# A change to a kernel

A Trainium2 kernel in raw Bass. Each change is traced through the code before it is run; then its result is given, and at the end why.

## The inputs

From the reference program:

~~~python
kernel_name = 'mk_decoder_postln_d2_seqx_r8_881eb0'
~~~

The reference program's inputs, by name, type and shape:

~~~text
x: float32 [4, 512, 128]
ctx_1024: float32 [4, 77, 128]
L0_attn_w_q: float32 [16, 128, 64]
L0_attn_w_k: float32 [16, 128, 64]
L0_attn_w_v: float32 [16, 128, 64]
L0_attn_w_o: float32 [1024, 128]
L0_xattn_wq: float32 [128, 128]
L0_xattn_bq: float32 [128]
L0_xattn_wk: float32 [128, 128]
L0_xattn_bk: float32 [128]
L0_xattn_wv: float32 [128, 128]
L0_xattn_bv: float32 [128]
L0_xattn_wo: float32 [128, 128]
L0_xattn_bo: float32 [128]
L0_ffn_auxfree_bias: float32 [8]
L0_ffn_router_w: float32 [8, 128]
L0_ffn_w1: float32 [8, 128, 128]
L0_ffn_w2: float32 [8, 128, 128]
L1_attn_W_q: float32 [128, 128]
L1_attn_b_q: float32 [128]
L1_attn_W_k: float32 [128, 128]
L1_attn_b_k: float32 [128]
L1_attn_W_v: float32 [128, 128]
L1_attn_b_v: float32 [128]
L1_attn_W_o: float32 [128, 128]
L1_attn_b_o: float32 [128]
L1_xattn_Wq: float32 [128, 1024]
L1_xattn_Wkv: float32 [128, 2048]
L1_xattn_Wo: float32 [1024, 128]
L1_xattn_ln1_w: float32 [128]
L1_xattn_ln1_b: float32 [128]
L1_xattn_ln2_w: float32 [128]
L1_xattn_ln2_b: float32 [128]
L1_ffn_up: float32 [8, 256, 128]
L1_ffn_gate: float32 [8, 256, 128]
L1_ffn_down: float32 [8, 128, 256]
L1_ffn_router: float32 [8, 128]
L1_ffn_w_up_s: float32 [256, 128]
L1_ffn_w_gate_s: float32 [256, 128]
L1_ffn_w_down_s: float32 [128, 256]
~~~

## The kernel

This version passes the check below. Parts that the changes do not touch are left out, as marked.

~~~python
import math
from contextlib import ExitStack
import concourse.bass as bass
from concourse import mybir
F32 = mybir.dt.float32
F32R = mybir.dt.float32r
U32 = mybir.dt.uint32
ALU = mybir.AluOpType
ACT = mybir.ActivationFunctionType
AX = mybir.AxisListType.X
P = 128
BATCH = 4
T = 512
TT = T // P
CTX = 77
HEADS = 16
DH = 64
INNER = HEADS * DH
NC = INNER // P
DB = P // HEADS
EXP = 8
HID = 256
KEYS = T + CTX
KPAD = 592
CTX_K = KPAD - T
PAIRS = HEADS // 2
SLOTS = 5
TILES = HEADS * TT
CPAD = CTX + 1
EPS = 1e-5
TH = T // HEADS
PER_BATCH = {
# ... lines 33 to 49 left out
    "fold_D": HEADS, "resid_D": 1, "zero_D": 1, "qkv_D": 3, "qk32_D": 2, "hi_D": 2, "lo_D": 2, "scratch0_D": 64, "scratch1_D": 64,
    "qk0_D": 48, "qk1_D": 48, "qk2_D": 48, "qk3_D": 48, "score_D": TILES, "negmax_D": TILES, "prob_D": TILES, "mask_D": HEADS,
    "dsum_D": HEADS, "rec_D": 4, "w_D": 3, "v_D": 1, "r_D": 3, "r_last_D": 1, "spread_D": 2, "ov_D": 2, "proj_D": 1,
    "resid_E": 1, "xt_F": 1, "x32_F": 1, "gate_F": 2 * EXP + 2, "gated_F": 2 * EXP + 2, "var_F": 2, "rstd_F": 2, "xn_F": TT,
    "route_F": 1, "up_F": 2 * EXP + 2, "silu_F": 2 * EXP + 2, "h_F": 2 * EXP + 2, "down_F": EXP + 1, "acc_F": EXP + 1,
}
def build(nc, a):
    with ExitStack() as ctx:
        def sb(name, shape, dt=F32):
            return ctx.enter_context(nc.sbuf_tensor(name, shape, dt))
        def sem(name):
            return ctx.enter_context(nc.semaphore(name))
        signals = []
        def sig(name):
            signals.append(sem(name))
            return signals[-1]
        def sigs(tag, names):
            return {n: sig(f"{n}_{tag}") for n in names.split()}
        ps = ctx.enter_context(nc.psum_tensor("ps", [P, 8, 512], F32))
        pair = [ps[:, 2 * i:2 * i + 2, :].rearrange("p b c -> p (b c)") for i in range(3)]
        OB, YB = ps[:, 6, :], ps[:, 7, :]
# ... lines 71 to 82 left out
        x_in, c_in, cz, cT = sb("x_in", [P, TT, P]), sb("c_in", [P, P]), sb("cz", [P, P]), sb("cT", [P, CTX])
        x0, x1, res, x6 = (sb(n, [P, TT, P]) for n in ("x0", "x1", "res", "x6"))
        keyh, keyl, key32 = sb("keyh", [P, KPAD], F32R), sb("keyl", [P, KPAD], F32R), sb("key32", [P, KPAD])
        xh, xl = keyh[:, 0:T], keyl[:, 0:T]
        stats, mv, veps, rstd = sb("stats", [P, TT, 6]), sb("mv", [P, TT, 2]), sb("veps", [P, TT]), sb("rstd", [P, TT])
        mv6, veps6, rstd6 = sb("mv6", [P, TT, 2]), sb("veps6", [P, TT]), sb("rstd6", [P, TT])
        veps5, rstd5 = sb("veps5", [P, TT]), sb("rstd5", [P, TT])
        negm, sums, rec, diag = (sb(n, [P, TILES]) for n in ("negm", "sums", "rec", "diag"))
        minus_max, ctx_max = sb("minus_max", [P, TT, 2, DH]), sb("ctx_max", [P, 2, TT])
        over_sum = sb("over_sum", [P, T])
# ... lines 93 to 100 left out
        AW, RW = 15872, 4 * HEADS * P
        arena, arena_r = sb("arena", [P, AW]), sb("arena_r", [P, RW], F32R)
        def parts(base, *widths):
            at, out = 0, []
            for w in widths:
                out.append(base[:, at:at + w])
                at += w
            assert at <= base.shape[1], at
            return out
# ... lines 110 to 115 left out
        V = V.rearrange("p (k n) -> p k n", k=5)
        ZT = rest[0:NC - 1] + [res[:].rearrange("p t d -> p (t d)")]
# ... lines 118 to 124 left out
        kb = [v.rearrange("p (h j) -> p h j", h=HEADS) for v in (kb_h, kb_l)]
        k32, khB, klB = parts(x0[:].rearrange("p t d -> p (t d)"), CTX, CTX, CTX)
        q32, aoT, xb, *pb = parts(arena, *[T] * 3, *[8 * CTX] * 4, *[8 * P] * 2)
        pb, pbtf = pb[0:4], pb[4:6]
        pb = [v.rearrange("p (h j) -> p h j", h=8) for v in pb]
        pbt = [v.rearrange("p (h q) -> p h q", h=8) for v in pbtf]
        QW = HEADS * P
# ... lines 132 to 136 left out
        ht = [v.rearrange("p (c t) -> p c t", c=2) for v in (h0, h1)]
        silu = [silu0, silu1]
        ex, dg, rr = [ex0, ex1], [v.rearrange("p (i q) -> p i q", i=4) for v in (dg0, dg1)], rr.rearrange("p (i t) -> p i t", i=4)
        q_scratch = [nc.dram_tensor(f"q_scratch{n}", [2, DB, quarters, HEADS, P], F32, kind="Internal").ap()
                     for n, quarters in enumerate((1, 3))]
        k_scratch = [nc.dram_tensor(f"k_scratch{n}", [2, DB, quarters, 4, HEADS, TH], F32, kind="Internal").ap()
                     for n, quarters in enumerate((1, 3))]
        w_scratch = nc.dram_tensor("w_scratch", [2, P, 6 * INNER], F32, kind="Internal").ap()
        def weights_spread(u):
            shape = [P, 4, 4, TH]
            out = rr[:, :, P * u:P * u + P].rearrange("p i (e t) -> p i e t", e=4)
            w = diag[:, 16 * u:16 * u + 16].rearrange("p (e i) -> p i e", i=4)
            return out, w[:, :, :, None].to_broadcast(shape), tok_eye[:][:, None, None, :].to_broadcast(shape)
        first_x_in, first_in, plain_in, w_hi, w_lo = sem("first_x_in"), sem("first_in"), sem("plain_weights_in"), sem("weights_hi"), sem("weights_lo")
        split_in = {n: sem(n + "_in") for n in split_to}
        const_ok, kept_A, kept_E = sem("constants_set"), sem("split_weights_kept_A"), sem("split_weights_kept_E")
        last_stored = sem("last_out_stored")
        loaded, stored = sig("batch_loaded"), sig("out_stored")
        vstep = sig("vector_step")
        var_ok, rstd_ok, xn_ok = sig("variance_ready"), sig("rstd_ready"), sig("x_ready")
        x32_ok = sig("xT_copied")
        xt_mm, xh_ok, xl_ok = sig("xT_product"), sig("xT_hi"), sig("xT_lo")
        key_ok = sig("keys_scaled")
        att_in, next_in = sig("attention_weights_in"), sig("next_weights_in")
        idx_ok = sig("router_logits_copied")
        next_x, x_split, x_split_hi = sig("next_x_loaded"), sig("next_x_split"), sig("next_x_hi")
        PAIR = "qk_mm qk_hi qk_lo max negmax mt mrow score prob padd pv z sum recip norm proj"
        att = {"A": sigs("A", PAIR), "E": sigs("E", PAIR + " v_mm v_act v_dve ctx_mm ctx_hi ctx_lo cmax cneg negall resid")}
        next_head = sigs("next_A", "v_mm v_act qk_mm qk_hi qk_lo max negmax mt mrow")
        head_signals = [*next_head.values(), x_split, x_split_hi]
        BEGUN = {"A": (4, TT, 1), "E": (0, 0, 0)}
        B_ = sigs("B", "kv ksplit kb v vzero vm q_mm q score sub prob rec norm tr pt pv aot resid proj")
        C_ = sigs("C", "route gin gexp up act down acc")
        D_ = sigs("D", "fold resid zero qkv qk32 hi lo scratch0 scratch1 qk0 qk1 qk2 qk3 score negmax prob mask dsum rec w v r r_last spread ov proj")
        F_ = sigs("F", "xt x32 route gate up silu gated h down acc var rstd xn")
        expert_signals = [*F_.values(), idx_ok]
        split_loads = [(raw[i], a[n]) for i, n in enumerate(split_to)]
        small = ("wkB", "wvB")
        first_loads = [(head_mask[:], a["head_mask"]), (bkB[:], a["bkB"]), (bqB[:], a["bqB"]), (bD[:], a["bD"]), (lnE[:], a["lnE"]),
                       (ident[:], a["ident"]), (tok_eye[:], a["tok_eye"]), (expert_no[:], a["expert_no"])]
        first_loads += [(t[:], a[n].partition_broadcast(P)) for n, t in rows_w.items()]
        first_loads += [(plain_w[n][:], a[n]) for n in small]
        plain_loads = [(t[:], a[n]) for n, t in plain_w.items() if n not in small] + [(spread[:], a["spread"]), (att_wo[:], a["woA"])]
        def batch_inputs(one):
            return [(x_in[:], a["x"][one]), (c_in[0:CTX], a["ctx"][one]), (cT[:], a["cT"][one])]
        first_loads += batch_inputs(0)
        PLAIN_IN = 16 * len(plain_loads)
        SLOTS_F = [TILES * k // (2 * EXP - 1) for k in range(2 * EXP - 1)]
        EARLY = 2 * EXP + 2 - len(SLOTS_F)
        batch = [0]
        def past(signal):
            shift = 1 if signal in head_signals else -1 if signal in expert_signals else 0
            return (batch[0] + shift) * PER_BATCH[signal.name]
        def normed(k):
            return 1 + TT * k
        def await_count(engine, signal, count):
            if count > 0:
                engine.wait_ge(signal, past(signal) + count)
        def half_normed(k, half):
            return 2 * k + half if k else 1
        ATTENTION_W, OTHER_W = list(split_to)[0:6], list(split_to)[6:]
        setup = ctx.enter_context(ExitStack())
        block = setup.enter_context(nc.Block())
        @block.sync
        def _(sp):
            for n, (dst, src), name in zip(range(len(split_loads)), split_loads, split_to):
                sp.dma_start(dst, src).then_inc(split_in[name], 16)
                if n == 2:
                    sp.dma_start(xT_in, a["xT"][0]).then_inc(first_x_in, 16)
            sp.wait_ge(w_lo, 3)
            sp.dma_start(w_scratch[1], kept).then_inc(kept_E, 16)
        @block.gpsimd
        def _(pool):
            nc.gpsimd.memset(neg_half[:], -0.5).then_inc(const_ok, 1)
            nc.gpsimd.memset(euler[:], math.e).then_inc(const_ok, 1)
        @block.scalar
        def _(act):
            for n, r in zip(ATTENTION_W, raw):
                act.wait_ge(split_in[n], 16)
                nc.scalar.mul(split_to[n][0], r, DH ** -0.5 if n in ("wqA", "wqE") else 1.0).then_inc(w_hi, 1)
        @block.vector
        def _(dve):
            nc.vector.memset(key32[:, KEYS:KPAD], 0.0).then_inc(const_ok, 1)
            nc.vector.memset(x1[:], 0.0).then_inc(const_ok, 1)
            nc.vector.memset(negm[:], 0.0).then_inc(const_ok, 1)
            nc.vector.memset(ones[:], 1.0).then_inc(const_ok, 1)
            nc.vector.memset(minus_max[:], 0.0).then_inc(const_ok, 1)
            nc.vector.memset(lift[:].bitcast(F32), 0.0).then_inc(const_ok, 1)
            for i, (n, r) in enumerate(zip(ATTENTION_W, raw)):
                h, l = split_to[n]
                dve.wait_ge(w_hi, i + 1)
                nc.vector.scalar_tensor_tensor(out=l, in0=r, scalar=DH ** -0.5 if i in (0, 3) else 1.0, in1=h.bitcast(F32),
                                               op0=ALU.mult, op1=ALU.subtract).then_inc(w_lo, 1)
            dve.wait_ge(const_ok, 8)
            for hh in range(2):
# ... lines 232 to 236 left out
        def _(sp):
            for dst, src in first_loads:
                sp.dma_start(dst, src).then_inc(first_in, 16)
            sp.dma_start(w_scratch[0], att_w[:].bitcast(F32)).then_inc(kept_A, 16)
            for dst, src in plain_loads:
                sp.dma_start(dst, src).then_inc(plain_in, 16)
# ... lines 243 to 245 left out
            def product(out, lhsT, rhs):
                (lh, ll), (rh, rl) = lhsT, rhs
                for n, (x, y) in enumerate(((lh, rh), (lh, rl), (ll, rh))):
                    ins = pe.matmul(out, x, y, start=n == 0, stop=n == 2, skip_group_check=True)
                return ins
            def project(w, p, bank):
                product(ps[:, bank, :], [x[:, P * p:P * p + P] for x in w], (xh, xl)).then_inc(h["qk_mm"], 1)
# ... lines 253 to 317 left out
        def _(sp):
            for b in range(BATCH):
# ... lines 320 to 326 left out
                for i in range(2):
                    sp.wait_ge(D_["hi"] if i == 0 else D_["lo"], past(D_["hi"] if i == 0 else D_["lo"]) + 1)
                    sp.dma_start(q_scratch[0][i].rearrange("x u c t -> c x u t"), qk_hl[i][:, 0:P]).then_inc(D_["scratch0"], 16)
                for i in range(2):
                    sp.wait_ge(D_["hi"] if i == 0 else D_["lo"], past(D_["hi"] if i == 0 else D_["lo"]) + 2)
                    sp.dma_start(k_scratch[0][i].rearrange("x u e c t -> c x (u e) t"), qk_hl[2 + i][:, 0:P]).then_inc(D_["scratch0"], 16)
                for i in range(2):
# ... lines 334 to 367 left out
        def _(pool):
            def inverse_roots(b, k, eps_var=veps, root=rstd):
                for half in range(2 if k else 1):
                    rows, t = (P, slice(2 * half, 2 * half + 2)) if k else (CTX, slice(0, 1))
                    pool.wait_ge(var_ok, past(var_ok) + half_normed(k, half))
                    nc.gpsimd.tensor_tensor(root[0:rows, t], eps_var[0:rows, t], neg_half[0:rows, t], ALU.pow).then_inc(rstd_ok, 1)
            def expert_inverse_roots():
                for half in range(2):
                    t = slice(2 * half, 2 * half + 2)
                    pool.wait_ge(F_["var"], past(F_["var"]) + half + 1)
                    nc.gpsimd.tensor_tensor(rstd6[:, t], veps6[:, t], neg_half[:, t], ALU.pow).then_inc(F_["rstd"], 1)
            def add_probs(s, nk, p):
                rows = [P] * TT + [CTX]
                for k in range(1, nk):
                    n = (nk - 1) * p + k - 1
                    first = pt[nk * p % SLOTS] if k == 1 else acc[p % 2]
                    pool.wait_ge(s["prob"], past(s["prob"]) + nk * p + k + 1)
                    if k >= 2:
                        pool.wait_ge(s["padd"], past(s["padd"]) + n)
                    elif p >= 2:
                        pool.wait_ge(s["sum"], past(s["sum"]) + p - 1)
                    r = rows[k]
                    nc.gpsimd.tensor_tensor(acc[p % 2][0:r], first[0:r], pt[(nk * p + k) % SLOTS][0:r], ALU.add).then_inc(s["padd"], 1)
            for b in range(BATCH):
# ... lines 392 to 419 left out
                pool.wait_ge(xn_ok, past(xn_ok) + normed(1))
                nc.gpsimd.tensor_tensor(xb.rearrange("p (t d) -> p t d", t=TT), x0[:], rows_w["boB"][:][:, None, :].to_broadcast([P, TT, P]),
                                        ALU.add).then_inc(B_["resid"], 1)
                for n in range(2 * TT):
# ... lines 424 to 432 left out
                pool.wait_ge(xn_ok, past(xn_ok) + normed(3))
                nc.gpsimd.tensor_tensor(xd.rearrange("p (t d) -> p t d", t=TT), x0[:],
                                        rows_w["boD"][:][:, None, :].to_broadcast([P, TT, P]), ALU.add).then_inc(D_["resid"], 1)
                for e in range(HEADS):
# ... lines 437 to 461 left out
        def _(pe):
            XT = (xh, xl)
# ... lines 464 to 467 left out
            def mm(out, lhsT, rhs, start=True, stop=True):
                return pe.matmul(out, lhsT, rhs, start=start, stop=stop, skip_group_check=True)
            def mm3(out, lhsT, rhs):
                (lh, ll), (rh, rl) = lhsT, rhs
                mm(out, lh, rh, stop=False)
                mm(out, lh, rl, start=False, stop=False)
                return mm(out, ll, rh, start=False)
            def cols(pieces, at):
                return [p[:, at] for p in pieces]
            def stay_warm(n, bank=0):
                for _ in range(n):
                    mm(ps[:, bank, :], split_w["wqB"][0][:], split_w["w1C"][0][:, 0:512])
            def transpose_x(b, k, src, idle, bank=0):
                stay_warm(idle, bank)
                for t in range(TT):
                    pe.wait_ge(xn_ok, past(xn_ok) + normed(k - 1) + t + 1)
                    ins = pe.transpose(YB[:, tok[t]], src[:, t], ident[:])
                ins.then_inc(xt_mm, 1)
            def one_value(h, nk, g, banks, split=True):
                k, half = divmod(g, 2)
                if g >= 4:
                    pe.wait_ge(h["v_act"] if g % 2 == 0 or not split else h["v_dve"], past(h["v_act"] if g % 2 == 0 or not split else h["v_dve"]) + (g - 3 if not split else (g - 4) // 2 + 1))
                mm3(ps[0:rows[k], banks[g % 4], :], cols((keyh, keyl), key[k]),
                    cols(wv, slice(512 * half, 512 * half + 512))).then_inc(h["v_mm"], 1)
            def head_project(h, w, p, bank):
                mm3(ps[:, bank, :], cols(w, slice(P * p, P * p + P)), XT).then_inc(h["qk_mm"], 1)
            def head_max(h, q):
                if q >= 1:
                    pe.wait_ge(h["negmax"], past(h["negmax"]) + q)
                for hh, r in enumerate(heads):
                    ins = mm(ps[:, 6 + hh, :], qh[0][r, tok[q]], kh[0][r, 0:T])
                ins.then_inc(h["max"], 1)
            def head_rows(h, bank):
                for q in range(TT):
                    ins = pe.transpose(ps[:, bank, tok[q]], minus_max[:, q].rearrange("p hh c -> p (hh c)"), ident[:])
                ins.then_inc(h["mt"], 1)
            def begin_attention(s, nk):
                pe.wait_ge(xl_ok, past(xl_ok) + 4)
                pe.wait_ge(att_in, past(att_in) + 32)
                for p in range(PAIRS):
                    half, at = divmod(p, PAIRS // 2)
                    ins = mm3(ps[:, 6 + half, CTX_K * at:CTX_K * at + CTX_K], cols(wk, slice(P * p, P * p + P)),
                              cols((keyh, keyl), slice(T, KPAD)))
                ins.then_inc(s["ctx_mm"], 1)
                head_project(s, wk, 0, 2)
                head_project(s, wq, 0, 3)
                one_value(s, nk, 0, (0, 1, 4, 5))
                one_value(s, nk, 1, (0, 1, 4, 5))
                pe.wait_ge(s["ctx_lo"], past(s["ctx_lo"]) + 1)
                pe.wait_ge(s["qk_hi"], past(s["qk_hi"]) + 2)
                for q in range(TT):
                    head_max(s, q)
                    one_value(s, nk, 2 * q + 2, (0, 1, 4, 5))
                    one_value(s, nk, 2 * q + 3, (0, 1, 4, 5))
                pe.wait_ge(s["qk_lo"], past(s["qk_lo"]) + 2)
                head_project(s, wk, 1, 2)
                head_project(s, wq, 1, 3)
                pe.wait_ge(s["v_act"], past(s["v_act"]) + nk)
                pe.wait_ge(s["v_dve"], past(s["v_dve"]) + nk)
                ctx_maxes(s, 0)
                pe.wait_ge(s["qk_lo"], past(s["qk_lo"]) + 4)
                pe.wait_ge(s["negall"], past(s["negall"]) + 1)
                head_rows(s, 3)
            def ctx_maxes(s, p):
                if p >= 1:
                    pe.wait_ge(s["qk_lo"], past(s["qk_lo"]) + 2 * p + 2)
                for q in range(TT):
                    for hh, r in enumerate(heads):
                        ins = mm(ps[:, 4 + hh, CPAD * q:CPAD * q + CPAD], qh[p % 3][r, tok[q]], ctx_kh[r, CTX_K * p:CTX_K * p + CPAD])
                ins.then_inc(s["cmax"], 1)
            def attention(b, stage, nk, beside=None):
# ... lines 539 to 541 left out
                def project_k(p):
                    await_count(pe, s["qk_lo"], 2 * p - 1 - qk0 if p > 2 else 0)
                    if nk > TT:
                        pe.wait_ge(s["cneg"], past(s["cneg"]) + p)
                    elif p <= 2:
                        pe.wait_ge(B_["v"], past(B_["v"]) + 1)
                    mm3(ps[:, 5, :], cols(wk, slice(P * p, P * p + P)), XT).then_inc(s["qk_mm"], 1)
                def project_q(p):
                    await_count(pe, s["qk_lo"], 2 * p - qk0 if p > 2 else 0)
                    mm3(ps[:, 4, :], cols(wq, slice(P * p, P * p + P)), XT).then_inc(s["qk_mm"], 1)
                def max_tile(p, q):
                    n = TT * p + q
                    if q == 0:
                        await_count(pe, s["qk_hi"], 2 * p + 2 - qk0)
                    await_count(pe, s["negmax"], n - max0)
                    for hh, r in enumerate(heads):
                        ins = mm(ps[:, 6 + hh, :], qh[p % 3][r, tok[q]], kh[p % 3][r, 0:T])
                    ins.then_inc(s["max"], 1)
                def max_rows(p):
                    pe.wait_ge(s["negmax"] if nk == TT else s["negall"], past(s["negmax"] if nk == TT else s["negall"]) + (TT * (p + 1) - max0 if nk == TT else p + 1))
                    if p >= 2:
                        pe.wait_ge(s["recip"], past(s["recip"]) + 2 * (p - 1))
                    for q in range(TT):
                        ins = pe.transpose(ps[:, 3, tok[q]], minus_max[:, q].rearrange("p hh c -> p (hh c)"), ident[:])
                    ins.then_inc(s["mt"], 1)
                def key_cols(main, ctx, p, k):
                    return main[p % 3][:, tok[k]] if k < TT else ctx[:, CTX_K * p:CTX_K * p + CTX]
                def score(p, k):
                    i, n = p % 3, rows[k]
# ... lines 571 to 583 left out
                def weigh(p, k):
                    pe.wait_ge(s["prob"], past(s["prob"]) + nk * p + k + 1)
                    if k == 0 and p >= 1:
                        pe.wait_ge(s["z"], past(s["z"]) + p)
                    for hh, r in enumerate(heads):
                        c = DH * (2 * p + hh)
                        ins = mm(ps[r, 2, :], V[0:rows[k], k, c:c + DH],
                                 pt[(nk * p + k) % SLOTS][0:rows[k], T * hh:T * hh + T], start=k == 0, stop=k == nk - 1)
                    ins.then_inc(s["pv"], 1)
                def total(p):
                    pe.wait_ge(s["padd"], past(s["padd"]) + (nk - 1) * (p + 1))
                    if p + 1 < PAIRS:
                        pe.wait_ge(s["mrow"], past(s["mrow"]) + p + 2 - row0)
                    elif begin_next:
                        pe.wait_ge(h["mrow"], past(h["mrow"]) + 1)
                    if p == PAIRS - 1:
                        pe.wait_ge(s["recip"], past(s["recip"]) + 2 * p)
                    for hh, r in enumerate(heads):
                        ins = mm(ps[r, 3, :], ones[:], acc[p % 2][:, T * hh:T * hh + T])
                    ins.then_inc(s["sum"], 1)
# ... lines 604 to 617 left out
                def next_projections(p):
                    if p == 0:
                        pe.wait_ge(next_in, past(next_in) + 16)
                        pe.wait_ge(x_split, past(x_split) + 1)
                        pe.wait_ge(s["qk_lo"], past(s["qk_lo"]) + 2 * PAIRS)
                        pe.wait_ge(s["cneg"], past(s["cneg"]) + PAIRS)
                    else:
                        pe.wait_ge(h["qk_lo"], past(h["qk_lo"]) + 2)
                    head_project(h, wk, p, 5)
                    head_project(h, wq, p, 4)
                def next_max(q):
                    if q == 0:
                        pe.wait_ge(h["qk_hi"], past(h["qk_hi"]) + 2)
                        pe.wait_ge(s["negmax"], past(s["negmax"]) + TT * PAIRS)
                    head_max(h, q)
# ... lines 633 to 686 left out
                for c in range(NC - 2):
                    project_chunk(c)
                for k in range(2 if nk == TT else 3, nk):
                    weigh(last, k)
                total(last)
# ... lines 692 to 695 left out
            def next_values():
                h = next_head
                pe.wait_ge(h["negmax"], past(h["negmax"]) + TT)
                pe.wait_ge(att["E"]["prob"], past(att["E"]["prob"]) + (TT + 1) * PAIRS)
                for g in range(2 * TT):
                    one_value(h, TT, g, (0, 1, 6, 7), split=False)
            def project(b, s, ready, srcT, w, out):
                pe.wait_ge(ready, past(ready) + 1)
                for t in range(TT):
                    ins = mm(out[:, tok[t]], srcT[:, tok[t]], w[:])
                ins.then_inc(s["proj"], 1)
            def small_heads_kv(b):
                if b:
                    pe.wait_ge(loaded, past(loaded))
                if b:
                    pe.wait_ge(att["E"]["resid"], past(att["E"]["resid"]))
                mm(ps[:, 4, 0:CTX], plain_w["wkB"][:], cT[:])
                mm(ps[0:CTX, 5, 0:P], cT[:], plain_w["wvB"][:]).then_inc(B_["kv"], 1)
            def small_heads(b):
                s = B_
                pe.wait_ge(xl_ok, past(xl_ok) + 1)
                mm3(ps[:, 7, :], cols(split_w["wqB"], slice(0, P)), XT).then_inc(s["q_mm"], 1)
                stay_warm(8)
                pe.wait_ge(s["kb"], past(s["kb"]) + 1)
                pe.wait_ge(s["vm"], past(s["vm"]) + 1)
                pe.wait_ge(s["q"], past(s["q"]) + 1)
                for n in range(2 * TT + 4):
# ... lines 723 to 731 left out
                    if m == 0:
                        stay_warm(8, 6)
                    if 0 <= m < 2 * TT:
                        pe.wait_ge(s["norm"], past(s["norm"]) + m + 1)
# ... lines 736 to 751 left out
            def route(s, w):
                for t in range(TT):
                    ins = mm(YB[:, EXP * t:EXP * t + EXP], key32[:, tok[t]], plain_w[w][:])
                ins.then_inc(s["route"], 1)
# ... lines 756 to 765 left out
                    if e >= 1:
                        d = e - 1
                        pe.wait_ge(s["act"], past(s["act"]) + e)
                        if d >= 3:
                            pe.wait_ge(s["acc"], past(s["acc"]) + d - 2)
                        for t in range(TT):
                            ins = mm(ps[:, 2 + d % 3, tok[t]], ht[d % 2][:, 0, tok[t]], plain_w["w2C"][:, d, :])
                        ins.then_inc(s["down"], 1)
                    if b and e == 4:
                        experts_xt()
            def experts_xt():
                if batch[0] < BATCH:
                    pe.wait_ge(xn_ok, past(xn_ok))
                for t in range(TT):
                    if batch[0] == BATCH:
                        pe.wait_ge(xn_ok, past(xn_ok) - TT + t + 1)
                    ins = pe.transpose(OB[:, tok[t]], x6[:, t], ident[:])
                ins.then_inc(F_["xt"], 1)
            def gate(j, bank):
                e, c = divmod(j, 2)
                mm(ps[:, bank, :], plain_w["gateF"][:, e, P * c:P * c + P], key32[:, 0:T]).then_inc(F_["gate"], 1)
            def up(j, bank):
                e, c = divmod(j, 2)
                mm(ps[:, bank, :], plain_w["upF"][:, e, P * c:P * c + P], key32[:, 0:T]).then_inc(F_["up"], 1)
            def down(d, bank):
                pe.wait_ge(F_["h"], past(F_["h"]) + 2 * d + 2)
                for t in range(TT):
                    for c in range(2):
                        ins = mm(ps[:, bank, tok[t]], ht[d % 2][:, c, tok[t]], plain_w["downF"][:, d, c, :], start=c == 0, stop=c == 1)
                ins.then_inc(F_["down"], 1)
            def gate_beside(j):
                pe.wait_ge(F_["gated"], past(F_["gated"]) + j)
                gate(j, 5)
            def up_beside(j):
                pe.wait_ge(F_["h"], past(F_["h"]) + j)
                up(j, 6)
            def down_beside(d):
                pe.wait_ge(F_["acc"], past(F_["acc"]) + d)
                down(d, 7)
            def diagonal_attention(b, experts):
                s = D_
                if experts:
                    pe.wait_ge(F_["x32"], past(F_["x32"]) + 1)
                    gate(0, 5)
                    up(0, 6)
                    route(F_, "rF")
                    pe.wait_ge(idx_ok, past(idx_ok) + 1)
                transpose_x(b, 3, x0, 0 if experts else 22)
                pe.wait_ge(xl_ok, past(xl_ok) + 3)
                for i in range(3):
                    mm3(ps[:, i, :], cols(split_w["wD"], slice(P * i, P * i + P)), XT).then_inc(s["qkv"], 1)
                if experts:
                    for j in range(1, EARLY):
                        gate_beside(j)
                        up_beside(j)
                        if j >= 3 and j % 2 == 1:
                            down_beside((j - 3) // 2)
                pe.wait_ge(s["v"], past(s["v"]) + 1)
                for n in range(TILES):
                    e, i = divmod(n, 4)
                    u = e // 4
                    if n % 16 == 0:
                        pe.wait_ge(s[f"qk{u}"], past(s[f"qk{u}"]) + 48)
                    if n >= 5:
                        pe.wait_ge(s["prob"], past(s["prob"]) + n - 4)
                    mm(ps[:, n % 5, :], ks[u % 2][:, e % 4, 4 * i:4 * i + 4, :].rearrange("p c t -> p (c t)"),
                       qs[u % 2][:, :, TH * (e % 4):TH * (e % 4) + TH]).then_inc(s["score"], 1)
                    if experts and n in SLOTS_F:
                        gate_beside(EARLY + SLOTS_F.index(n))
                    if experts and n - 1 in SLOTS_F:
                        up_beside(EARLY + SLOTS_F.index(n - 1))
                    if experts and n - 2 in SLOTS_F:
                        j = EARLY + SLOTS_F.index(n - 2)
                        if j % 2 == 1:
                            down_beside((j - 3) // 2)
                if experts:
                    down_beside(EXP)
                pe.wait_ge(s["prob"], past(s["prob"]) + TILES - 4)
                pe.wait_ge(s["r"], past(s["r"]) + 3)
                for u in range(TT):
                    if u == TT - 1:
                        pe.wait_ge(s["r_last"], past(s["r_last"]) + 1)
                    for i in range(4):
                        ins = mm(ps[:, 4 if u < TT - 1 else 0, tok[u]], spread[:, i, :], rr[:, i, tok[u]], start=i == 0, stop=i == 3)
                    if u >= TT - 2:
                        ins.then_inc(s["spread"], 1)
                for t in range(TT):
                    pe.wait_ge(s["ov"], past(s["ov"]) + (1 if t < TT - 1 else 2))
                    ins = mm(ps[:, 1, tok[t]], ovT[:, tok[t]], plain_w["woD"][:])
                ins.then_inc(s["proj"], 1)
                if experts:
                    pe.wait_ge(F_["acc"], past(F_["acc"]) + EXP + 1)
            def swiglu_experts():
                s = F_
                pe.wait_ge(s["x32"], past(s["x32"]) + 1)
                for j in range(2 * EXP + 4):
                    if j == 2:
                        route(s, "rF")
                    if j < 2 * EXP + 2:
                        if j >= 2:
                            pe.wait_ge(s["h"], past(s["h"]) + j - 1)
                        gate(j, 2 * (j % 2))
                        up(j, 2 * (j % 2) + 1)
                    if j >= 3 and j % 2 == 1:
                        d = (j - 3) // 2
                        if d >= 2:
                            pe.wait_ge(s["acc"], past(s["acc"]) + d - 1)
                        down(d, 4 + d % 2)
            for b in range(BATCH):
                batch[0] = b
                attention(b, "A", TT)
                transpose_x(b, 1, x0, 22)
                small_heads(b)
                transpose_x(b, 2, x1, 18)
                gelu_experts(b)
                diagonal_attention(b, b > 0)
                stay_warm(14, 5)
                pe.wait_ge(xn_ok, past(xn_ok) + normed(0))
                pe.transpose(OB[:, 0:CTX], cz[0:CTX, :], ident[0:CTX, 0:CTX]).then_inc(xt_mm, 1)
                transpose_x(b, 4, x0, 0, 5)
                begin_attention(att["E"], TT + 1)
                attention(b, "E", TT + 1, next_values)
            batch[0] = BATCH
            stay_warm(22)
            experts_xt()
            swiglu_experts()
        @block.scalar
        def _(act):
            rows = [P] * TT + [CTX]
            def x_hi(b, j, src=None):
                if src is None:
                    act.wait_ge(xt_mm, past(xt_mm) + j)
                    nc.scalar.copy(xh, YB).then_inc(xh_ok, 1)
                else:
                    nc.scalar.copy(keyh[:, 0:src.shape[1]], src).then_inc(xh_ok, 1)
            def head_hi(h, dst, bank, n):
                act.wait_ge(h["qk_mm"], past(h["qk_mm"]) + n)
                nc.scalar.copy(dst, ps[:, bank, :]).then_inc(h["qk_hi"], 1)
            def one_value(h, g, banks):
                k, half = divmod(g, 2)
                act.wait_ge(h["v_mm"], past(h["v_mm"]) + g + 1)
                nc.scalar.copy(V[0:rows[k], k, 512 * half:512 * half + 512], ps[0:rows[k], banks[g % 4], :]).then_inc(h["v_act"], 1)
            def head_rows(h, bank):
                act.wait_ge(h["mt"], past(h["mt"]) + 1)
                nc.scalar.copy(mrow, ps[:, bank, :]).then_inc(h["mrow"], 1)
            def begin_attention(s):
                act.wait_ge(s["ctx_mm"], past(s["ctx_mm"]) + 1)
                nc.scalar.copy(ctx_kh.rearrange("p (b c) -> p b c", b=2), ps[:, 6:8, 0:PAIRS // 2 * CTX_K]).then_inc(s["ctx_hi"], 1)
                head_hi(s, kh[0], 2, 1)
                head_hi(s, qh[0], 3, 2)
                for g in range(0, 2 * TT + 2, 2):
                    one_value(s, g, (0, 1, 4, 5))
                head_hi(s, kh[1], 2, 3)
                head_hi(s, qh[1], 3, 4)
                head_rows(s, 3)
            def attention(b, stage, nk):
                s, h = att[stage], next_head
                qk0, max0, row0 = BEGUN[stage]
                begin_next = nk > TT and b + 1 < BATCH
                def k_hi(p):
                    act.wait_ge(s["qk_mm"], past(s["qk_mm"]) + 2 * p + 1 - qk0)
                    nc.scalar.copy(kh[p % 3], ps[:, 5, :]).then_inc(s["qk_hi"], 1)
                def q_hi(p):
                    act.wait_ge(s["qk_mm"], past(s["qk_mm"]) + 2 * p + 2 - qk0)
                    nc.scalar.copy(qh[p % 3], ps[:, 4, :]).then_inc(s["qk_hi"], 1)
                def max_rows(p):
                    act.wait_ge(s["mt"], past(s["mt"]) + p + 1 - row0)
                    nc.scalar.copy(mrow, ps[:, 3, :]).then_inc(s["mrow"], 1)
                def prob(p, k):
                    i, n = nk * p + k, rows[k]
                    act.wait_ge(s["score"], past(s["score"]) + i + 1)
                    if b == 0 and nk == TT and i == 1:
                        act.wait_ge(kept_E, 16)
                    if i >= SLOTS:
                        old, ok = divmod(i - SLOTS, nk)
                        act.wait_ge(s["pv"], past(s["pv"]) + i - SLOTS + 1)
                        act.wait_ge(s["padd"], past(s["padd"]) + (nk - 1) * old + max(ok, 1))
                    nc.scalar.activation(pt[i % SLOTS][0:n].rearrange("p (hh t) -> p hh t", hh=2), ps[0:n, 0:2, :], ACT.Exp
                                         ).then_inc(s["prob"], 1)
                def keep_z(p):
                    act.wait_ge(s["pv"], past(s["pv"]) + nk * (p + 1))
                    nc.scalar.copy(ZT[p], ps[:, 2, :]).then_inc(s["z"], 1)
                for p in range(PAIRS):
                    more = p + 2 < PAIRS
                    prob(p, 0)
                    if p >= 1:
                        keep_z(p - 1)
                    for k in range(1, nk):
                        prob(p, k)
                    if more:
                        k_hi(p + 2)
                        q_hi(p + 2)
                    elif begin_next:
                        i = p + 2 - PAIRS
                        head_hi(h, kh[i], 5, 2 * i + 1)
                        head_hi(h, qh[i], 4, 2 * i + 2)
                    if p + 1 < PAIRS:
                        max_rows(p + 1)
                    elif begin_next:
                        head_rows(h, 3)
                keep_z(PAIRS - 1)
                if begin_next:
                    for g in range(2 * TT):
                        one_value(h, g, (0, 1, 6, 7))
            def gate_tanh(j):
                f = F_
                act.wait_ge(f["gate"], past(f["gate"]) + j + 1)
                if j >= 2:
                    act.wait_ge(f["h"], past(f["h"]) + j - 1)
                nc.scalar.activation(silu[j % 2], ps[:, 5, :], ACT.Tanh, scale=0.5).then_inc(f["silu"], 1)
            def experts_x():
                act.wait_ge(F_["xt"], past(F_["xt"]) + 1)
                nc.scalar.copy(key32[:, 0:T], OB).then_inc(F_["x32"], 1)
            for b in range(BATCH):
# ... lines 980 to 1015 left out
                if b:
                    for j in range(1, EARLY):
                        gate_tanh(j)
                for n in range(TILES):
                    e, i = divmod(n, 4)
                    if e >= 2 and i == 0:
                        act.wait_ge(s["mask"], past(s["mask"]) + e - 1)
                    act.wait_ge(s["negmax"], past(s["negmax"]) + n + 1)
                    nc.scalar.activation(ex[e % 2][:, T * i:T * i + T], ps[:, n % 5, :], ACT.Exp,
                                         bias=negm[:, n:n + 1], accum_out=sums[:, n:n + 1]).then_inc(s["prob"], 1)
                    if b and n in SLOTS_F:
                        gate_tanh(EARLY + SLOTS_F.index(n))
                act.wait_ge(key_ok, past(key_ok) + 1)
                x_hi(b, 4, key32[:])
# ... lines 1030 to 1040 left out
        def _(dve):
# ... lines 1042 to 1046 left out
            def link(ins):
                steps[0] += 1
                ins.then_inc(vstep, 1)
                dve.wait_ge(vstep, steps[0])
            def over(t, shape, axis):
                at = [slice(None)] * t.ndim
                at.insert(axis, None)
                return t[tuple(at)].to_broadcast(shape)
# ... lines 1055 to 1069 left out
            HALVES = [slice(0, 2), slice(2, 4)]
            def apply_norm(k, src, dst, rows=P, n=TT, root=rstd):
                for i, h in enumerate(HALVES if n == TT else [slice(0, n)]):
                    dve.wait_ge(rstd_ok, past(rstd_ok) + half_normed(k, i))
                    if k == 6 and i == 0 and batch[0]:
                        dve.wait_ge(stored, past(stored))
                    for t in range(h.start, h.stop):
                        v.tensor_scalar(dst[0:rows, t, :], src[0:rows, t, :], mv[0:rows, t, 0:1], root[0:rows, t:t + 1],
                                        ALU.subtract, ALU.mult).then_inc(xn_ok, 1)
            def norm(b, k, src, dst, rows=P, n=TT, beside=None):
                norm_stats(src, mv, veps, var_ok, rows, HALVES if n == TT else [slice(0, n)])
                if beside is not None:
                    beside()
                apply_norm(k, src, dst, rows, n)
            def norm_of_norm(src, once, twice):
                norm_stats(src, mv, veps, None, P, HALVES)
                for h in HALVES:
                    v.tensor_scalar(veps5[:, h], mv[:, h, 1], 1.0 + EPS, EPS * EPS, ALU.mult, ALU.add).then_inc(var_ok, 1)
                for h in HALVES:
                    v.tensor_scalar(veps[:, h], mv[:, h, 1], EPS, None, ALU.add).then_inc(var_ok, 1)
                apply_norm(4, src, twice, root=rstd5)
            def experts_stats():
                dve.wait_ge(F_["acc"], past(F_["acc"]) + EXP + 1)
                norm_stats(x6, mv6, veps6, F_["var"], P, HALVES)
            def experts_norm():
                for i, h in enumerate(HALVES):
                    dve.wait_ge(F_["rstd"], past(F_["rstd"]) + i + 1)
                    for t in range(h.start, h.stop):
                        v.tensor_scalar(x6[:, t, :], x6[:, t, :], mv6[:, t, 0:1], rstd6[:, t:t + 1],
                                        ALU.subtract, ALU.mult).then_inc(F_["xn"], 1)
            def x_copy(b, k):
                dve.wait_ge(xt_mm, past(xt_mm) + k)
                v.tensor_copy(key32[:, 0:T], YB).then_inc(x32_ok, 1)
            def x_lo(b, j, src=None, width=T):
                dve.wait_ge(xh_ok, past(xh_ok) + j)
                v.tensor_tensor(keyl[:, 0:width], YB if src is None else src, keyh[:, 0:width].bitcast(F32),
                                         ALU.subtract).then_inc(xl_ok, 1)
            def head_lo(h, dst, hi, bank, n):
                dve.wait_ge(h["qk_hi"], past(h["qk_hi"]) + n)
                v.tensor_tensor(dst, ps[:, bank, :], hi.bitcast(F32), ALU.subtract).then_inc(h["qk_lo"], 1)
            def one_value(h, g, banks):
                k, half = divmod(g, 2)
                dve.wait_ge(h["v_mm"], past(h["v_mm"]) + g + 1)
                v.tensor_copy(V[0:rows[k], k, 512 * half:512 * half + 512], ps[0:rows[k], banks[g % 4], :]).then_inc(h["v_dve"], 1)
            def head_max(h, q):
                dve.wait_ge(h["max"], past(h["max"]) + q + 1)
                v.tensor_reduce(minus_max[:, q, :, 0], ps[:, 6:8, :], AX, ALU.max, negate=True).then_inc(h["negmax"], 1)
            def split_next_x():
                v.tensor_copy(xh, xT_in).then_inc(x_split_hi, 1)
                dve.wait_ge(x_split_hi, past(x_split_hi) + 1)
                v.tensor_tensor(xl, xT_in, xh.bitcast(F32), ALU.subtract).then_inc(x_split, 1)
            def begin_attention(s):
                dve.wait_ge(s["ctx_hi"], past(s["ctx_hi"]) + 1)
                v.tensor_tensor(ctx_kl.rearrange("p (b c) -> p b c", b=2), ps[:, 6:8, 0:PAIRS // 2 * CTX_K],
                                ctx_kh.rearrange("p (b c) -> p b c", b=2).bitcast(F32), ALU.subtract).then_inc(s["ctx_lo"], 1)
                head_lo(s, kl[0], kh[0], 2, 1)
                head_lo(s, ql[0], qh[0], 3, 2)
                one_value(s, 1, (0, 1, 4, 5))
                for q in range(TT):
                    head_max(s, q)
                    one_value(s, 2 * q + 3, (0, 1, 4, 5))
                head_lo(s, kl[1], kh[1], 2, 3)
                head_lo(s, ql[1], qh[1], 3, 4)
                ctx_maxes(s, 0)
                all_keys_max(s, 0)
            def ctx_maxes(s, p):
                dve.wait_ge(s["cmax"], past(s["cmax"]) + p + 1)
                v.tensor_reduce(ctx_max[:], ps[:, 4:6, 0:TT * CPAD].rearrange("p hh (q j) -> p hh q j", q=TT)[:, :, :, 0:CTX], AX, ALU.max,
                                negate=True).then_inc(s["cneg"], 1)
            def all_keys_max(s, p):
                dve.wait_ge(s["negmax"], past(s["negmax"]) + TT * (p + 1))
                dve.wait_ge(s["cneg"], past(s["cneg"]) + p + 1)
                m = minus_max[:, :, :, 0]
                v.tensor_tensor(m, m, ctx_max[:].rearrange("p hh q -> p q hh"), ALU.min).then_inc(s["negall"], 1)
            def attention(b, stage, nk):
# ... lines 1145 to 1147 left out
                def k_lo(p):
                    dve.wait_ge(s["qk_hi"], past(s["qk_hi"]) + 2 * p + 1 - qk0)
                    v.tensor_tensor(kl[p % 3], ps[:, 5, :], kh[p % 3].bitcast(F32), ALU.subtract).then_inc(s["qk_lo"], 1)
                def q_lo(p):
                    dve.wait_ge(s["qk_hi"], past(s["qk_hi"]) + 2 * p + 2 - qk0)
                    v.tensor_tensor(ql[p % 3], ps[:, 4, :], qh[p % 3].bitcast(F32), ALU.subtract).then_inc(s["qk_lo"], 1)
                def max_tile(p, q):
                    dve.wait_ge(s["max"], past(s["max"]) + TT * p + q + 1 - max0)
                    v.tensor_reduce(minus_max[:, q, :, 0], ps[:, 6:8, :], AX, ALU.max, negate=True).then_inc(s["negmax"], 1)
                def reciprocal(p, half):
                    if half == 0:
                        dve.wait_ge(s["sum"], past(s["sum"]) + p + 1)
                        if p >= 1:
                            dve.wait_ge(s["norm"], past(s["norm"]) + p)
                    c = slice(T // 2 * half, T // 2 * half + T // 2)
                    v.reciprocal(over_sum[:, c], ps[:, 3, c]).then_inc(s["recip"], 1)
                def normalise(p):
                    dve.wait_ge(s["recip"], past(s["recip"]) + 2 * p + 2)
                    dve.wait_ge(s["z"], past(s["z"]) + p + 1)
                    v.tensor_tensor(ZT[p], ZT[p], over_sum[:], ALU.mult).then_inc(s["norm"], 1)
                for p in range(PAIRS):
# ... lines 1169 to 1201 left out
                    if p >= 1:
                        reciprocal(p - 1, 0 if nk > TT else 1)
                    if ahead:
                        max_tile(p + 1, 2)
# ... lines 1206 to 1229 left out
            def small_heads_kv(b):
                s = B_
                dve.wait_ge(s["kv"], past(s["kv"]) + 1)
                link(v.tensor_scalar(k32, ps[:, 4, 0:CTX], bkB[:, 0:1], None, ALU.add))
                link(v.tensor_copy(khB.bitcast(F32R), k32))
                v.tensor_tensor(klB.bitcast(F32R), k32, khB, ALU.subtract).then_inc(s["ksplit"], 1)
                v.tensor_tensor(v_b[:], ps[0:CTX, 5, 0:P], rows_w["bvB"][0:CTX], ALU.add).then_inc(s["v"], 1)
            def small_heads(b):
# ... lines 1238 to 1242 left out
                for n in range(2 * TT + 1):
                    if n < 2 * TT:
                        half = n % 2
                        S = ps[:, 2 * half:2 * half + 2, 0:4 * CPAD].rearrange("p b (h j) -> p b h j", h=4)[:, :, :, 0:CTX]
# ... lines 1247 to 1259 left out
            def pick(b, scores):
                for t in range(TT):
                    ins = v.max(top[:, t, :], scores[:, t, :])
                link(ins)
                for t in range(TT):
                    ins = v.max_index(idx[:, t, :], top[:, t, :], scores[:, t, :])
                link(ins)
                link(v.tensor_copy(idxf[:], idx[:]))
            def one_hot(dst, n):
                return v.tensor_tensor(dst[:], over(expert_no[:], [P, TT, EXP], 1),
                                       idxf[:, :, n:n + 1].to_broadcast([P, TT, EXP]), ALU.is_equal)
            def accumulate(s, e, x, out, bank, weighted=True):
# ... lines 1272 to 1274 left out
                for t in range(TT):
                    base = (x if e == 0 else out)[:, t, :]
                    o = ps[:, bank, P * t:P * t + P]
                    if weighted:
                        ins = v.scalar_tensor_tensor(out=out[:, t, :], in0=o, scalar=comb[:, t, e:e + 1], in1=base,
                                                     op0=ALU.mult, op1=ALU.add)
                    else:
                        ins = v.tensor_tensor(out[:, t, :], o, base, ALU.add)
                ins.then_inc(s["acc"], 1)
# ... lines 1284 to 1307 left out
            def gated(j):
                f = F_
                dve.wait_ge(f["silu"], past(f["silu"]) + j + 1)
                v.scalar_tensor_tensor(out=silu[j % 2], in0=silu[j % 2], scalar=1.0, in1=ps[:, 5, :],
                                       op0=ALU.add, op1=ALU.mult).then_inc(f["gated"], 1)
            def hidden(j):
                f = F_
                e, c = divmod(j, 2)
                dve.wait_ge(f["gated"], past(f["gated"]) + j + 1)
                dve.wait_ge(f["up"], past(f["up"]) + j + 1)
                if e >= 2 and c == 0:
                    dve.wait_ge(f["down"], past(f["down"]) + e - 1)
                v.scalar_tensor_tensor(out=ht[e % 2][:, c, :], in0=silu[j % 2], scalar=0.5, in1=ps[:, 6, :],
                                       op0=ALU.mult, op1=ALU.mult).then_inc(f["h"], 1)
            def add_expert(d):
                accumulate(F_, d, x6, x6, 7, weighted=d < EXP)
            def copy_logits():
                dve.wait_ge(F_["route"], past(F_["route"]) + 1)
                v.tensor_copy(lg[:], YB[:, 0:TT * EXP].rearrange("p (t e) -> p t e", t=TT)).then_inc(idx_ok, 1)
            def choose():
                dve.wait_ge(idx_ok, past(idx_ok) + 1)
                pick(b, lg)
                link(one_hot(comb, 0))
            def diagonal_sum(d):
                s = D_
                dve.wait_ge(s["fold"], past(s["fold"]) + d + 1)
                v.tensor_reduce(diag[:, 4 * d:4 * d + 4], dg[d % 2][:, :, 0:P // 2], AX, ALU.add).then_inc(s["dsum"], 1)
                if d % 4 == 3:
                    c = slice(4 * d - 12, 4 * d + 4)
                    v.reciprocal(rec[:, c], sums[:, c]).then_inc(s["rec"], 1)
            def diagonal_attention(b, experts):
                s = D_
                norm(b, 3, res, x0, beside=copy_logits if experts else None)
                if experts:
                    gated(0)
                x_lo(b, 3)
                if experts:
                    hidden(0)
                for i, dst in enumerate((qd, kd)):
# ... lines 1347 to 1352 left out
                v.tensor_scalar(vT, ps[:, 2, :], bD[:, 2:3], None, ALU.add).then_inc(s["v"], 1)
                if experts:
                    gated(1)
                    hidden(1)
                    choose()
                    for j in range(2, EARLY):
                        gated(j)
                        hidden(j)
                        if j >= 3 and j % 2 == 1:
                            add_expert((j - 3) // 2)
                for n in range(TILES):
                    e, i = divmod(n, 4)
                    dve.wait_ge(s["score"], past(s["score"]) + n + 1)
                    v.tensor_reduce(negm[:, n:n + 1], ps[:, n % 5, :], AX, ALU.max, negate=True).then_inc(s["negmax"], 1)
                    if experts and n - 2 in SLOTS_F:
                        gated(EARLY + SLOTS_F.index(n - 2))
                    if experts and n - 3 in SLOTS_F:
                        hidden(EARLY + SLOTS_F.index(n - 3))
                    if experts and n - 4 in SLOTS_F:
                        j = EARLY + SLOTS_F.index(n - 4)
                        if j % 2 == 1:
                            add_expert((j - 3) // 2)
                    if e >= 2 and i == 3:
                        diagonal_sum(e - 2)
                if experts:
                    if SLOTS_F[-1] + 4 >= TILES:
                        add_expert(EXP - 1)
                    diagonal_sum(HEADS - 2)
                    add_expert(EXP)
                    experts_stats()
                else:
                    diagonal_sum(HEADS - 2)
                diagonal_sum(HEADS - 1)
                c = slice(TILES - 16, TILES)
                dve.wait_ge(s["rec"], past(s["rec"]) + 4)
                link(v.tensor_tensor(diag[:, c], diag[:, c], rec[:, c], ALU.mult))
# ... lines 1389 to 1407 left out
            for b in range(BATCH):
# ... lines 1409 to 1411 left out
                dve.wait_ge(B_["kb"], past(B_["kb"]) + 1)
                norm(b, 1, res, x0)
                x_lo(b, 1)
                small_heads(b)
# ... lines 1416 to 1423 left out
                link(v.tensor_tensor(res[:], tiles(ps[:, 1, :]), tiles(xd), ALU.add))
                norm_of_norm(res, x1, x0)
                dve.wait_ge(xt_mm, past(xt_mm) + 4)
                v.tensor_scalar(key32[:, T:KEYS], OB[:, 0:CTX], lnE[:, 0:1], lnE[:, 1:2], ALU.mult, ALU.add)
# ... lines 1428 to 1445 left out
def kernel(**inputs):
# ... lines 1447 to 1452 left out
    def out_proj(w):
        return w.reshape(NC, P, P).transpose(1, 0, 2)
# ... lines 1455 to 1459 left out
    arrays = {
# ... lines 1461 to 1465 left out
        "expert_no": np.tile(np.arange(EXP, dtype=f32), (P, 1)),
# ... lines 1467 to 1485 left out
    aps = {k: nc.dram_tensor(k + "_dram", v.shape, mybir.dt.from_np(v.dtype), kind="ExternalInput").ap()
           for k, v in arrays.items()}
    aps["out"] = nc.dram_tensor("out_dram", (BATCH, P, TT, P), F32, kind="ExternalOutput").ap()
# ... lines 1489 to 1493 left out
~~~

## The check

Each version is built for the chip and then run in the instruction-level simulator with its race detector on. The run must end, and the outputs must be finite and agree with the reference within bounds. A version can fail by a data race, a semaphore race, a deadlock, NaN or inf, wrong values, a read of memory that it has not written, or a refusal by the build. The simulator fills memory that was never written with NaN and refuses most reads of bytes that still belong to an earlier tile.

## Change 1, to the kernel above

~~~diff
--- before.py
+++ after.py
@@ -181,7 +181,7 @@
             return [(x_in[:], a["x"][one]), (c_in[0:CTX], a["ctx"][one]), (cT[:], a["cT"][one])]
         first_loads += batch_inputs(0)
         PLAIN_IN = 16 * len(plain_loads)
-        SLOTS_F = [TILES * k // (2 * EXP - 1) for k in range(2 * EXP - 1)]
+        SLOTS_F = [TILES * k // (2 * EXP - 2) for k in range(2 * EXP - 2)]
         EARLY = 2 * EXP + 2 - len(SLOTS_F)
         batch = [0]
         def past(signal):
@@ -810,7 +810,8 @@
                     up(0, 6)
                     route(F_, "rF")
                     pe.wait_ge(idx_ok, past(idx_ok) + 1)
-                transpose_x(b, 3, x0, 0 if experts else 22)
+                transpose_x(b, 3, x0, 6 if experts else 22, 3)
+                stay_warm(5, 3)
                 pe.wait_ge(xl_ok, past(xl_ok) + 3)
                 for i in range(3):
                     mm3(ps[:, i, :], cols(split_w["wD"], slice(P * i, P * i + P)), XT).then_inc(s["qkv"], 1)
@@ -820,6 +821,7 @@
                         up_beside(j)
                         if j >= 3 and j % 2 == 1:
                             down_beside((j - 3) // 2)
+                stay_warm(3 if experts else 40, 3)
                 pe.wait_ge(s["v"], past(s["v"]) + 1)
                 for n in range(TILES):
                     e, i = divmod(n, 4)
@@ -883,6 +885,7 @@
                 pe.wait_ge(xn_ok, past(xn_ok) + normed(0))
                 pe.transpose(OB[:, 0:CTX], cz[0:CTX, :], ident[0:CTX, 0:CTX]).then_inc(xt_mm, 1)
                 transpose_x(b, 4, x0, 0, 5)
+                stay_warm(10, 5)
                 begin_attention(att["E"], TT + 1)
                 attention(b, "E", TT + 1, next_values)
             batch[0] = BATCH
~~~

### Trace

1. Hunks in order.
 - `SLOTS_F` goes from 15 entries to 14, so `EARLY` goes from 3 to 4. It touches the F_ semaphores, banks 5, 6 and 7, `ht`, `silu` and `x6`.
 - `transpose_x(b, 3, ...)` has its idle matmuls moved from bank 0 to bank 3, with 6 of them when `experts`. Five more into bank 3 follow it.
 - `stay_warm(3 if experts else 40, 3)` is added before the wait on `s["v"]`.
 - `stay_warm(10, 5)` is added before `begin_attention`.

2. Slots by hand. 64k//14 gives 0, 4, 9, 13, 18, 22, 27, 32, 36, 41, 45, 50, 54, 59. Early j is 0..3 and in-loop j is 4..17, so gates total 18 = `2 * EXP + 2`. Downs: j=3 gives d=0 early, j=5..17 odd give d=1..7, and `down_beside(EXP)` gives d=8, nine in all, matching `"down_F": EXP + 1`. The DVE side uses the same formulas. `SLOTS_F[-1] + 4` = 63, below 64, so `add_expert(7)` falls at n=63 inside the loop. The counts agree.

3. Can the early down or the new spacing deadlock? On PE at j=3, `gate_beside(3)` needs gated 3, `up_beside(3)` needs h 3, and `down(0, 7)` needs h 2. DVE runs gated/hidden 2, then 3, then `add_expert(0)`, and none of these waits on a later PE instruction. ACT runs `gate_tanh(1..3)`, needing h up to 2. In the loop at slot 9 (j=6), gated 6 comes from j=5 at DVE n=6, and h 6 for the up at n=10 comes from n=7. At slot 59 (j=17), gated 17 comes from slot 54 at n=56, and the down at n=61 needs h 16. Score n needs only prob n-4. No cycle is seen. The printed part of `accumulate` lacks its wait, so that line is not judged.

4. Is bank 7 free for the early `down(0, 7)`? Its earlier contents are the x transposes, read by `x_hi` and `x_lo`. PE passed `pe.wait_ge(xl_ok, past(xl_ok) + 3)` first, and `x_lo` itself waits on `xh_ok`. `comb` is made by `choose()`, ahead of `add_expert(0)` on DVE. This closes.

5. Who still uses bank 3 when the idle matmuls start? `transpose_x` opens with `stay_warm(idle, bank)`, before any `pe.wait_ge(xn_ok, ...)`. In batch 0, `diagonal_attention(b, b > 0)` has experts False, so the block is skipped with its waits, and 22 matmuls write `ps[:, 3, :]` directly after `gelu_experts(b)`.

6. The last work of `gelu_experts` is `ins = mm(ps[:, 2 + d % 3, tok[t]], ht[d % 2]..., plain_w["w2C"][:, d, :])`. With EXP = 8 the downs run to d=7. Banks: d=5 uses 4, d=6 uses 2, d=7 uses 2 + 1 = 3. The loop header is left out, but eight experts need d=7. The waits ahead of that down are act 8 and `s["acc"]` at d - 2 = 5, meaning experts 0..4. Neither waits for expert 7's own read. The printed tail after it is only `if b and e == 4`, and then the function ends.

7. The reader of that down is DVE in `accumulate`: `o = ps[:, bank, P * t:P * t + P]` feeding `scalar_tensor_tensor`. It can start only once down 7 has completed. PE meanwhile proceeds straight into the bank 3 matmuls with start=True. The first wait relating PE to later DVE work is on `xn_ok` for the norm, after all 22 writes. So the write of bank 3 and DVE's read of expert 7's output are unordered. The Trainium skill's PSUM page says a TensorE write and a VectorE read of one bank and quadrant at once is a collision, and that the bank must be guarded by a semaphore. The old bank 0 avoided the down banks 2, 3 and 4.

8. For b > 0 the question is different. `pe.wait_ge(idx_ok, past(idx_ok) + 1)` stands before `transpose_x`. `copy_logits` runs inside `norm(b, 3, res, x0, ...)`, later on strict-FIFO DVE than the accumulation into `res`. Those batches look ordered, but batch 0 comes first.

9. The remaining warmers. The five after the transposes follow the `xn_ok` waits of norm 3, which reads the finished `res`, so bank 3 is idle. The 3 or 40 before `s["v"]` precede score n=3, with banks 0 to 2 holding the qkv products, and no printed reader uses bank 3. `stay_warm(10, 5)` follows `xn_ok` waits and the F_ acc wait, while the first value in bank 5 comes later from `one_value` g=3 on the same engine. These close.

10. Weighing: the slot change is consistent in counts and order. The fault is the bank 3 idle block in batch 0, certain as a missing order on every schedule. Damaged values of expert 7 would be its consequence, met only later. The forecast is a data race on PSUM bank 3 between PE's idle matmuls and DVE's accumulation of the last gelu expert.

Verdict before the run: it fails with a data race (chance of passing: 5 in 100).

### Result

The version failed with a data race.

~~~text
PsumBankConflict: PSUM bank conflict (core 0): DVE READ(ps) and the earlier PE WRITE(ps) both use PSUM bank 3, partitions 0-31, and nothing orders them: the earlier instruction is PE instruction #865 and engine DVE is only synchronized with PE instructions through #845.
Prior Instruction I-2830 :  PE Matmult out=[dt.float32@ps_set+1536:[[4096, 128], [1, 512]]] in=[dt.float32r@w1C_h_set:[[1024, 128], [1, 512]], dt.float32r@wqB_h_set:[[128, 128], [1, 128]]] start_tensor_calc=True stop_tensor_calc=True tile_size=(128, 128) tile_position=(0, 0) 
Current Instruction I-14659 : DVE TensorScalarPtr wait:S[acc_C]>=7 out=[dt.float32@res_set:[[512, 128], [1, 128]]] in=[dt.float32@ps_set+1536:[[4096, 128], [1, 128]], dt.float32@comb_set+7:[[32, 128], [1, 1]], dt.float32@res_set:[[512, 128], [1, 128]]] op0=AluOpType.mult reverse0=False op1=AluOpType.add reverse1=False apply_transpose=False is_tensor_scalar_addr=False is_scalar_tensor_tensor=True is_tensor_tensor_scan=False negate_second_output=False 
Prior Instruction Traceback:
  File 
~~~

## Trying a fix

Step 7 found this: PE instruction #865 is an idle matmul in bank 3, and the DVE read with comb_set+7, waiting for acc_C >= 7, is expert 7's accumulation, synchronized only through #845. Batch 0 needs a bank outside the downs' 2, 3 and 4; bank 0 served before.

~~~diff
--- before.py
+++ after.py
@@ -811,5 +811,5 @@
                     route(F_, "rF")
                     pe.wait_ge(idx_ok, past(idx_ok) + 1)
-                transpose_x(b, 3, x0, 6 if experts else 22, 3)
+                transpose_x(b, 3, x0, 6 if experts else 22, 3 if experts else 0)
                 stay_warm(5, 3)
                 pe.wait_ge(xl_ok, past(xl_ok) + 3)
~~~

Batch 0 again runs its 22 idle matmuls in bank 0, as the passing kernel did. Later batches keep bank 3, behind the idx_ok wait that follows the last accumulation on DVE. The five new matmuls in bank 3 follow the xn_ok waits. The remaining risk is the moved slots: the early down and its addition lean on partly left-out waits, though 14 slots and EARLY of 4 keep every printed count and order intact. Chance of passing: 88 in 100.

The patched version passed the check.

The run shows only the simulator's verdict on the whole patched version; no chip run was made. The patch cures the fault and adds no order; it gives up only the move of batch 0's 22 idle matmuls to bank 3. That later batches are safe "behind the idx_ok wait that follows the last accumulation on DVE" leans on left-out call order, which the forecast states as fact. No hunk was run alone.

## Why change 1 failed

The deciding rule, in the message and on the Trainium skill's PSUM page, is that two engines using one bank and quadrant must be ordered. Before the change no wait put the idle matmuls of batch 0 after DVE's read of expert 7's product either; their bank kept them apart from it, since bank 0 lies outside `ps[:, 2 + d % 3, ...]`.

On a chip, accesses that meet in time give a collision error and wrong reads by the same page, and these matmuls could also overwrite the product before DVE has read it.

The trace in hindsight. The trace's forecast was right, and steps 5 to 7 decided it. Two side remarks are too broad, though neither bears on the fault. Step 3 says that score n needs only prob n-4, but where `n % 16 == 0` the score also waits on `s[f"qk{u}"]` at 48. Step 9 says that `stay_warm(10, 5)` follows the F_ acc wait, but that wait stands under `if experts:` and is skipped in batch 0, where of the two waits it names only the `xn_ok` one stands before it.

Recounted: 14 slots ending at 59, `EARLY` = 4, 18 gates, nine downs, and `add_expert(7)` at n=63. Step 6 rested on a left-out loop header, which it named; the message settles it. Step 8 leans on the unprinted order of the calls around `norm(b, 3, ...)`. The patched version keeps the new slots, the six idle matmuls in bank 3 of the later batches, `stay_warm(5, 3)`, `stay_warm(3 if experts else 40, 3)` and `stay_warm(10, 5)`, so the simulator accepts together what steps 2 to 4, 8 and 9 closed there.

To carry over. When warm-up matmuls move to another PSUM bank, work out which earlier products in that bank may still be unread, those of the preceding loop's last turns among them, and check that their readers are ordered before the first idle write, directly or through other waits, in each branch such as batch 0.
